# A change to a kernel

A Trainium2 kernel in Tile for eight cores. Each change is traced through the code before it is run; then its result is given, and at the end why.

## The reference

~~~python
import numpy as np
import jax
import jax.numpy as jnp
def _softmax(x, axis=-1):
    return jax.nn.softmax(x, axis=axis)
def _gelu(x):
    return jax.nn.gelu(x, approximate=True)
def _silu(x):
    return jax.nn.silu(x)
def _sigmoid(x):
    return jax.nn.sigmoid(x)
def _layernorm(x, axis=-1, eps=1e-05):
    m = jnp.mean(x, axis=axis, keepdims=True)
    v = jnp.var(x, axis=axis, keepdims=True)
    return (x - m) / jnp.sqrt(v + eps)
def _scatter_add(tgt, idx, src, axis=0):
    return tgt.at[idx].add(src)
def _segment_sum(src, seg, n):
    return jax.ops.segment_sum(src, seg, n)
kernel_name = 'mk_adj_preln_d2_adj_r2_cf1188'
def setup_float32(seed: int=0):
    np.random.seed(seed)
    _w = jnp.asarray
    def _rec_inputs():
        import jax
        import jax.numpy as jnp
        _gk = jax.random.key(0)
        x = 7.22e-05 + 1 * jax.random.normal(jax.random.fold_in(_gk, 1), (2048, 512), jnp.float32)
        _w = (1.0 + jnp.arange(2048, dtype=jnp.float32)) ** (-0.5)
        _w = _w / _w.mean()
        _pij = jnp.clip(0.00195312 * _w[:, None] * _w[None, :], 0.0, 1.0)
        _a = jax.random.uniform(jax.random.fold_in(_gk, 2), (2048, 2048)) < _pij
        _a = jnp.logical_or(_a, jnp.swapaxes(_a, -1, -2))
        _a = jnp.logical_or(_a, jnp.eye(2048, dtype=bool))
        _af = _a.astype(jnp.float32)
        _d = jnp.maximum(_af.sum(-1), 1.0) ** (-0.5)
        _af = _af * _d[..., :, None] * _d[..., None, :]
        adj = _af
        return (x, adj)
    x, adj = _rec_inputs()
    def _L0_gnn_setup():
        import jax, jax.numpy as jnp
        import numpy as np
        N = 4096
        D = 512
        def adjacent_mat(adj):
            adj = adj + jnp.eye(adj.shape[0], dtype=adj.dtype)
            deg = jnp.sum(adj, axis=1)
            dinv = jnp.where(deg > 0, deg ** (-0.5), 0.0).astype(adj.dtype)
            return dinv[:, None] * adj * dinv[None, :]
        key = jax.random.key(0)
        k1, k2 = jax.random.split(key)
        x = jax.random.normal(k1, (N, D), dtype=jnp.float32)
        Coefficient2 = 1e-08 * jnp.ones((N, N), dtype=jnp.float32)
        A = jax.random.uniform(k2, (N, N), dtype=jnp.float32)
        return {'x': x, 'Coefficient2': Coefficient2, 'A': A}
    _L0_gnn_all = _L0_gnn_setup()
    _L0_gnn_in = {k: v for k, v in _L0_gnn_all.items() if k in ()}
    del _L0_gnn_all
    def _L1_gnn_setup():
        import jax, jax.numpy as jnp
        import numpy as np
        ALPHA = 0.2
        NEG = -9000000000000000.0
        N, NFEAT, NHID, NHEADS = (2048, 512, 64, 8)
        EMB = NHID * NHEADS
        key = jax.random.key(0)
        ks = jax.random.split(key, 16)
        x = jax.random.normal(ks[0], (N, NFEAT), dtype=jnp.float32)
        adj = (jax.random.uniform(ks[1], (N, N)) < 0.01).astype(jnp.float32)
        adj = jnp.maximum(adj, jnp.eye(N, dtype=jnp.float32))
        s = 0.05
        W = jax.random.normal(ks[2], (NHEADS, NFEAT, NHID), dtype=jnp.float32) * s
        a1 = jax.random.normal(ks[3], (NHEADS, NHID), dtype=jnp.float32) * s
        a2 = jax.random.normal(ks[4], (NHEADS, NHID), dtype=jnp.float32) * s
        W1 = jax.random.normal(ks[5], (EMB // 2, EMB), dtype=jnp.float32) * s
        b1 = jnp.zeros((EMB // 2,), dtype=jnp.float32)
        W2 = jax.random.normal(ks[6], (NFEAT // 4, EMB // 2), dtype=jnp.float32) * s
        b2 = jnp.zeros((NFEAT // 4,), dtype=jnp.float32)
        W3 = jax.random.normal(ks[7], (NFEAT // 2, NFEAT // 4), dtype=jnp.float32) * s
        b3 = jnp.zeros((NFEAT // 2,), dtype=jnp.float32)
        W4 = jax.random.normal(ks[8], (NFEAT, NFEAT // 2), dtype=jnp.float32) * s
        b4 = jnp.zeros((NFEAT,), dtype=jnp.float32)
        return {'x': x, 'adj': adj, 'W': W, 'a1': a1, 'a2': a2, 'W1': W1, 'b1': b1, 'W2': W2, 'b2': b2, 'W3': W3, 'b3': b3, 'W4': W4, 'b4': b4}
    _L1_gnn_all = _L1_gnn_setup()
    _L1_gnn_in = {k: v for k, v in _L1_gnn_all.items() if k in ('W', 'a1', 'a2', 'W1', 'b1', 'W2', 'b2', 'W3', 'b3', 'W4', 'b4')}
    del _L1_gnn_all
    return {'x': x, 'adj': adj, 'L1_gnn_W': _L1_gnn_in['W'], 'L1_gnn_a1': _L1_gnn_in['a1'], 'L1_gnn_a2': _L1_gnn_in['a2'], 'L1_gnn_W1': _L1_gnn_in['W1'], 'L1_gnn_b1': _L1_gnn_in['b1'], 'L1_gnn_W2': _L1_gnn_in['W2'], 'L1_gnn_b2': _L1_gnn_in['b2'], 'L1_gnn_W3': _L1_gnn_in['W3'], 'L1_gnn_b3': _L1_gnn_in['b3'], 'L1_gnn_W4': _L1_gnn_in['W4'], 'L1_gnn_b4': _L1_gnn_in['b4']}
def reference_float32(x, adj, L1_gnn_W, L1_gnn_a1, L1_gnn_a2, L1_gnn_W1, L1_gnn_b1, L1_gnn_W2, L1_gnn_b2, L1_gnn_W3, L1_gnn_b3, L1_gnn_W4, L1_gnn_b4):
    import jax
    import jax.numpy as jnp
    def _L0_gnn_ref(x, Coefficient2, A):
        import jax, jax.numpy as jnp
        import numpy as np
        N = 4096
        D = 512
        def adjacent_mat(adj):
            adj = adj + jnp.eye(adj.shape[0], dtype=adj.dtype)
            deg = jnp.sum(adj, axis=1)
            dinv = jnp.where(deg > 0, deg ** (-0.5), 0.0).astype(adj.dtype)
            return dinv[:, None] * adj * dinv[None, :]
        A_c = jax.lax.stop_gradient(A)
        adj = adjacent_mat((A_c + A_c.T) * 0.5)
        y = Coefficient2 @ adj
        y = y @ x
        return y
    def _L1_gnn_ref(x, adj, W, a1, a2, W1, b1, W2, b2, W3, b3, W4, b4):
        import jax, jax.numpy as jnp
        import numpy as np
        ALPHA = 0.2
        NEG = -9000000000000000.0
        N, NFEAT, NHID, NHEADS = (2048, 512, 64, 8)
        EMB = NHID * NHEADS
        Wh = jnp.einsum('nf,hfd->hnd', x, W)
        e_src = jnp.einsum('hnd,hd->hn', Wh, a1)
        e_dst = jnp.einsum('hnd,hd->hn', Wh, a2)
        e = jax.nn.leaky_relu(e_src[:, :, None] + e_dst[:, None, :], ALPHA)
        e = jnp.where(adj[None] > 0, e, NEG)
        att = jax.nn.softmax(e, axis=-1)
        h = jnp.einsum('hnm,hmd->hnd', att, Wh)
        h = jax.nn.elu(h)
        enc = jnp.transpose(h, (1, 0, 2)).reshape(x.shape[0], -1)
        out = jax.nn.relu(enc @ W1.T + b1)
        out = jax.nn.relu(out @ W2.T + b2)
        out = jax.nn.relu(out @ W3.T + b3)
        out = out @ W4.T + b4
        return out
    h = jnp.maximum(_layernorm(x, axis=-1), 0.0)
    x = x + _L0_gnn_ref(h, adj, adj)
    h = jnp.maximum(_layernorm(x, axis=-1), 0.0)
    x = x + _L1_gnn_ref(h, adj, L1_gnn_W, L1_gnn_a1, L1_gnn_a2, L1_gnn_W1, L1_gnn_b1, L1_gnn_W2, L1_gnn_b2, L1_gnn_W3, L1_gnn_b3, L1_gnn_W4, L1_gnn_b4)
    return x
_drawn_inputs = setup_float32
def setup_float32(seed=0):
    import zlib
    import numpy as np
    out = dict(_drawn_inputs(seed))
    spreads = {'L1_gnn_b1': (0.0, 0.73),
     'L1_gnn_b2': (0.0, 0.377),
     'L1_gnn_b3': (0.0, 0.1),
     'L1_gnn_b4': (0.0, 0.1)}
    factors = {'L1_gnn_a1': 8.0, 'L1_gnn_a2': 8.0}
    for name, (base, spread) in spreads.items():
        noise = np.random.default_rng([zlib.crc32(name.encode()), seed]).standard_normal(out[name].shape)
        drawn = base * np.exp(spread * noise) if base else spread * noise
        out[name] = jnp.asarray(drawn.astype(out[name].dtype))
    for name, factor in factors.items():
        out[name] = (out[name] * factor).astype(out[name].dtype)
    return out
def setup_inputs():
    return {k: jnp.asarray(v).astype(jnp.bfloat16) for k, v in setup_float32(0).items()}
def reference(**inputs):
    out = reference_float32(**{k: v.astype(jnp.float32) for k, v in inputs.items()})
    return jax.tree.map(lambda v: v.astype(jnp.bfloat16), out)
~~~

## The kernel

This version passes the check below.

~~~python
import contextlib
from concourse.libnrt import PhysicalAddress, get_dma_mask_from_physical, logical_to_physical_core_id
from concourse import mybir
import concourse.bass as bass
BF = mybir.dt.bfloat16
F32 = mybir.dt.float32
ALU = mybir.AluOpType
AF = mybir.ActivationFunctionType
AX = mybir.AxisListType
GROUPS = [list(range(8))]
SPLIT = [(9, 12, 7)] * 3 + [(8, 12, 6), (8, 12, 5), (8, 12, 5)] + [(9, 12, 6)] * 2
KA, KB, KC = 8, 13, 12
I32 = mybir.dt.int32
BIG = 1e30
LIMIT = 60.0
NWARM = 11
def input_shard_spec():
    return {}
def kernel(tc, ins, outs):
    nc = tc.nc
    V, A, P, T = nc.vector, nc.scalar, nc.gpsimd, nc.tensor
    x, adj = ins["x"], ins["adj"]
    out = outs[0]
    A.preload_act_table_set("natural_log_exp_and_others")
    def gather(dst, src, i):
        inc = cc.remote_dma_broadcast_einops(dst, src, remote_sem=cc.sems[i], repeat="R p f -> S p R f")
        cc.wait_inc(cc.sems[i], inc, acquire=[dst])
    with contextlib.ExitStack() as es:
        sb = es.enter_context(tc.sbuf_pool(name="sb", bufs=1))
        pt = es.enter_context(tc.psum_pool(name="pt", bufs=2))
        pm = es.enter_context(tc.psum_pool(name="pm", bufs=3))
        pa = es.enter_context(tc.psum_pool(name="pa", bufs=3))
        ident = sb.tile([128, 128], BF, name="ident")
        onesf = sb.tile([128, 128], BF, name="onesf")
        P.memset(onesf[:], 1.0)
        P.affine_select(ident[:], onesf[:], pattern=[[-1, 128]], compare_op=ALU.is_equal, fill=0.0,
                        base=0, channel_multiplier=1)
        stat = sb.tile([128, 8, 4], F32, name="stat")
        zf0 = sb.tile([128, 4096], BF, name="zf0")
        zf1 = sb.tile([128, 4096], BF, name="zf1")
        zf1c = [zf1[:, c * 2048:(c + 1) * 2048].rearrange("p (r f) -> p r f", r=8) for c in range(2)]
        zf0c = [zf0[:, c * 2048:(c + 1) * 2048].rearrange("p (r f) -> p r f", r=8) for c in range(2)]
        dall = sb.tile([128, 8, 16], F32, name="dall")
        wst = [sb.tile([128, 8, 3, 2, 66], BF, name=f"wst{j}") for j in range(4)]
        cl = sb.tile([128, 8, 128], BF, name="cl")
        P.memset(cl[:], 0.0)
        P.memset(cl[0:16], 1.0)
        fin = [zf0[:].rearrange("p (r f) -> p r f", r=8), zf1[:].rearrange("p (r f) -> p r f", r=8)]
        cc = es.enter_context(tc.collective(replica_groups=GROUPS, sems=13,
                                            shared_outs=[stat[:], zf0[:], zf1[:], dall[:], cl[:], *(w[:] for w in wst)]))
        ET = mybir.EngineType
        es.enter_context(tc.manual_schedule(engines={ET.PE, ET.Activation, ET.DVE, ET.Pool}))
        zeros = sb.tile([128, 512], BF, name="zeros")
        V.memset(zeros[:], 0.0)
        brow = sb.tile([128, 2, 2, 128], BF, name="brow")
        P.memset(brow[:], 0.0)
        epst = sb.tile([128, 1], F32, name="epst")
        V.memset(epst[:], 1e-5)
        rr = sb.tile([128, 8, 256], BF, name="rr")
        V.memset(rr[:], 0.0)
        V.tensor_scalar(rr[0:8], ident[0:8, 0:8].unsqueeze(2).to_broadcast([8, 8, 256]), -1.0, None, op0=ALU.mult)
        sel = sb.tile([16, 8], BF, name="sel")
        P.tensor_tensor(sel[:], ident[0:16, 8:16], ident[0:16, 0:8], op=ALU.subtract)
        rsel = sb.tile([128, 4, 128], BF, name="rsel")
        P.memset(rsel[:], 0.0)
        P.tensor_copy(rsel[0:16], ident[0:16, 8:12].unsqueeze(2).to_broadcast([16, 4, 128]))
        r16 = sb.tile([128, 256], BF, name="r16")
        P.memset(r16[:], 0.0)
        sgn = sb.tile([16, 2], F32, name="sgn")
        P.memset(sgn[:, 0:1], -0.8)
        P.memset(sgn[0:8, 0:1], 0.0)
        identf = sb.tile([128, 128], F32, name="identf")
        P.tensor_copy(identf[:], ident[:])
        rd_ = nc.dram_tensor("rd_", (4, 256), BF)
        l0_cm = tc.sbuf_pool(name="l0", bufs=1)
        l0 = l0_cm.__enter__()
        row0 = nc.sync.partition_id() * 256
        arow = l0.tile([128, 2, 2048], BF, name="arow")
        acol = l0.tile([128, 16, 256], BF, name="acol")
        xo = sb.tile([128, 2, 512], BF, name="xo")
        xf = l0.tile([128, 16, 512], BF, name="xf")
        nc.sync.dma_start(out=xo[:], in_=x[bass.ds(row0, 256), :].rearrange("(t p) f -> p t f", p=128))
        for q in range(4):
            nc.sync.dma_start(out=arow[:, :, q * 512:(q + 1) * 512],
                              in_=adj[bass.ds(row0, 256), q * 512:(q + 1) * 512].rearrange("(t p) m -> p t m", p=128))
        for q in range(4):
            nc.sync.dma_start(out=acol[:, q * 4:(q + 1) * 4, :],
                              in_=adj[q * 512:(q + 1) * 512, bass.ds(row0, 256)].rearrange("(k p) n -> p k n", p=128))
        def load_x(lo, hi):
            nc.sync.dma_start(out=xf[:, lo:hi, :], in_=x[lo * 128:hi * 128, :].rearrange("(k p) f -> p k f", p=128))
        load_x(0, 4)
        load_x(4, 7)
        heat = pa.tile([128, 512], F32, name="heat", tag="acc")
        def warm(n):
            for _ in range(n):
                T.matmul(heat[:], lhsT=zeros[:, 0:128], rhs=zeros[:], start=True, stop=True, skip_group_check=True)
        warm(8)
        st = sb.tile([128, 2, 6], F32, name="st")
        mv = sb.tile([128, 2, 2], F32, name="mv")
        for t in range(2):
            V.bn_stats(st[:, t, :], xo[:, t, :])
            V.bn_aggr(mv[:, t, :], st[:, t, :])
        vare = sb.tile([128, 2], F32, name="vare")
        nmean = sb.tile([128, 2], F32, name="nmean")
        V.tensor_scalar(vare[:], mv[:, :, 1], 1e-5, None, op0=ALU.add)
        sqv = sb.tile([128, 2], F32, name="sqv")
        V.tensor_scalar(nmean[:], mv[:, :, 0], -1.0, None, op0=ALU.mult)
        rsum = sb.tile([128, 2, 5], F32, name="rsum")
        V.memset(rsum[:, :, 4:5], 1.0)
        junk = l0.tile([128, 2, 512], BF, name="junk")
        at = sb.tile([128, 16, 256], BF, name="at")
        sp = l0.tile([128, 16, 256], BF, name="sp")
        rs = sb.tile([128, 2], F32, name="rs")
        tps = []
        degp = pm.tile([128, 2], F32, name="degp", tag="mm")
        T.matmul(degp[:], lhsT=zeros[:, 0:128], rhs=zeros[:, 0:2], start=True, stop=False, skip_group_check=True)
        def sum_cols(q):
            for k in range(q * 4, q * 4 + 4):
                for t in range(2):
                    T.matmul(degp[:, t:t + 1], lhsT=acol[:, k, t * 128:(t + 1) * 128], rhs=onesf[:, 0:1], start=False,
                             stop=k == 15, skip_group_check=True)
        def sum_rows(q):
            A.activation(junk[:, 0, :], arow[:, 0, q * 512:(q + 1) * 512], AF.Copy, scale=0.5, accum_out=rsum[:, 0, q:q + 1])
            V.tensor_scalar(junk[:, 1, :], arow[:, 1, q * 512:(q + 1) * 512], 0.5, 0.0, op0=ALU.mult, op1=ALU.add,
                            accum_out=rsum[:, 1, q:q + 1])
        def turn(q):
            tps.append(pt.tile([128, 4, 256], BF, name="tp", tag="tp"))
            for kk in range(4):
                for t in range(2):
                    k = q * 4 + kk
                    T.transpose(tps[q][:, kk, t * 128:(t + 1) * 128], arow[:, t, k * 128:(k + 1) * 128], ident[:])
        def keep(eng, q):
            (eng.copy if eng is A else eng.tensor_copy)(at[:, q * 4:(q + 1) * 4, :], tps[q][:])
        def add_s(q):
            V.tensor_tensor(sp[:, q * 4:(q + 1) * 4, :], at[:, q * 4:(q + 1) * 4, :], acol[:, q * 4:(q + 1) * 4, :], op=ALU.add)
        sum_rows(0)
        turn(0)
        keep(A, 0)
        sum_rows(1)
        turn(1)
        keep(V, 1)
        sum_rows(2)
        sum_rows(3)
        turn(2)
        turn(3)
        for q in range(4):
            sum_cols(q)
        keep(A, 2)
        keep(V, 3)
        V.tensor_reduce(rs[:], rsum[:], axis=AX.X, op=ALU.add)
        A.activation(sqv[:], vare[:], AF.Ln)
        A.activation(sqv[:], sqv[:], AF.Exp, scale=0.5)
        add_s(0)
        add_s(1)
        warm(NWARM)
        deg = sb.tile([128, 2], F32, name="deg")
        qq_ = sb.tile([128, 2], F32, name="qq_")
        pay = sb.tile([128, 2, 2], F32, name="pay")
        dinv = sb.tile([128, 2], F32, name="dinv")
        dhal = sb.tile([128, 2], F32, name="dhal")
        V.scalar_tensor_tensor(deg[:], degp[:], 0.5, rs[:], op0=ALU.mult, op1=ALU.add)
        V.scalar_tensor_tensor(qq_[:], deg[:], 1e-30, vare[:], op0=ALU.max, op1=ALU.mult)
        add_s(2)
        A.activation(qq_[:], qq_[:], AF.Ln)
        A.activation(qq_[:], qq_[:], AF.Exp, scale=-0.5)
        V.scalar_tensor_tensor(pay[:, :, 0], deg[:], 0.0, qq_[:], op0=ALU.is_gt, op1=ALU.mult)
        V.tensor_mul(pay[:, :, 1], nmean[:], pay[:, :, 0])
        gather(stat[:], pay[:].rearrange("p t c -> p (t c)"), 0)
        for k in (7, 10, 13):
            V.tensor_copy(xf[:, k, 0:1], pay[:, 0, 0:1])
        add_s(3)
        load_x(7, 10)
        load_x(10, 13)
        load_x(13, 16)
        wsb = sb.tile([128, 4, 8, 64], BF, name="wsb")
        ab = sb.tile([128, 2, 512], BF, name="ab")
        w1 = sb.tile([128, 2, 512], BF, name="w1")
        w2 = sb.tile([128, 256], BF, name="w2")
        w3 = sb.tile([128, 2, 128], BF, name="w3")
        w4 = sb.tile([128, 4, 256], BF, name="w4")
        bb = sb.tile([128, 1], BF, name="bb")
        b4 = sb.tile([128, 512], BF, name="b4")
        for tl in (wsb[:, 0, 0, 0:1], wsb[:, 1, 0, 0:1], wsb[:, 2, 0, 0:1], wsb[:, 3, 0, 0:1], ab[:, 0, 0:1], ab[:, 1, 0:1],
                   w2[:, 0:1], w3[:, 0, 0:1]):
            P.tensor_copy(tl, pay[:, 0, 0:1])
        for i in range(2):
            nc.sync.dma_start(out=ab[:, i, :], in_=ins[f"L1_gnn_a{i + 1}"][:, :].flatten().partition_broadcast(128))
        for kt in range(4):
            nc.sync.dma_start(out=wsb[:, kt], in_=ins["L1_gnn_W"][:, kt * 128:(kt + 1) * 128, :].rearrange("h p d -> p h d"))
        nc.sync.dma_start(out=w2[:], in_=ins["L1_gnn_W2"][:, :])
        nc.sync.dma_start(out=w3[:], in_=ins["L1_gnn_W3"][:, :].rearrange("(t p) f -> p t f", p=128))
        go = l0.tile([128, 2, 512], BF, name="go")
        V.tensor_mul(dinv[:], sqv[:], pay[:, :, 0])
        V.tensor_scalar(dhal[:], dinv[:], 0.5, None, op0=ALU.mult)
        for t in range(2):
            P.tensor_scalar(go[:, t, :], xo[:, t, :], pay[:, t, 0:1], pay[:, t, 1:2], op0=ALU.mult, op1=ALU.add)
            P.tensor_scalar(go[:, t, :], go[:, t, :], 0.0, dinv[:, t:t + 1], op0=ALU.max, op1=ALU.mult)
        g = l0.tile([128, 16, 512], BF, name="g")
        for k in range(16):
            sc, bi = stat[:, k // 2, (k % 2) * 2:(k % 2) * 2 + 1], stat[:, k // 2, (k % 2) * 2 + 1:(k % 2) * 2 + 2]
            if k in (1, 3, 6, 8, 10, 12, 14):
                A.activation(g[:, k, :], xf[:, k, :], AF.Relu, bias=bi, scale=sc)
                continue
            eng = V
            eng.tensor_scalar(g[:, k, :], xf[:, k, :], sc, bi, op0=ALU.mult, op1=ALU.add)
            if k in (0, 2, 15):
                eng.tensor_scalar(g[:, k, :], g[:, k, :], 0.0, None, op0=ALU.max)
            elif k in (5, 9, 13):
                two = g[:, 4:6, :] if k == 5 else g[:, k - 2:k + 1:2, :]
                V.tensor_scalar(two, two, 0.0, None, op0=ALU.max)
        wa = sb.tile([128, 4, 2, 8], BF, name="wa")
        wt = l0.tile([128, 4, 2, 8, 64], BF, name="wt")
        waf = sb.tile([128, 4, 2, 8], F32, name="waf")
        def mul_wa(eng, i, c):
            eng.tensor_tensor(wt[:, c, i], wsb[:, c], ab[:, i, :].rearrange("p (h d) -> p h d", h=8), op=ALU.mult)
        def sum_wa(i, c):
            V.tensor_reduce(waf[:, c, i, :], wt[:, c, i], axis=AX.X, op=ALU.add)
        mask = sb.tile([128, 16, 256], BF, name="mask")
        mbias = sb.tile([128, 16 - KC, 256], BF, name="mbias")
        flip = sb.tile([128, KB - KA, 256], mybir.dt.uint16, name="flip")
        atg = at[:].rearrange("p (r t) n -> p t r n", t=2)
        zo = [l0.tile([128, 512], BF, name=f"zo{t}") for t in range(2)]
        zps = [pm.tile([128, 512], F32, name="zp", tag="mm") for t in range(2)]
        for t, k in [(t, k) for k in range(7) for t in range(2)] + [(t, k) for t in range(2) for k in range(7, 16)]:
            T.matmul(zps[t][:], lhsT=sp[:, k, t * 128:(t + 1) * 128], rhs=g[:, k, :], start=k == 0, stop=k == 15)
        mul_wa(P, 0, 0)
        for t in range(2):
            for c in range(2):
                cs = slice(c * 256, c * 256 + 256)
                V.scalar_tensor_tensor(zo[t][:, cs], zps[t][:, cs], dhal[:, t:t + 1], go[:, t, cs], op0=ALU.mult, op1=ALU.add)
                gather((zf1c if t else zf0c)[c], zo[t][:, cs], ((1, 10), (2, 12))[t][c])
            if t == 0:
                for c in range(1, 3):
                    mul_wa(P, 0, c)
                sum_wa(0, 0)
                V.tensor_scalar(flip[:], atg[:, 1, KA - 8:KB - 8], 0.0, 32768.0, op0=ALU.is_le, op1=ALU.mult)
            else:
                for tl in (w1[:, 0, 0:1], w4[:, 0, 0:1], bb[:], brow[0:1, 0, 0, 0:1], brow[0:1, 1, 0, 0:1], b4[:, 0:1]):
                    P.tensor_copy(tl, zo[1][0:tl.shape[0], 0:1])
                mul_wa(P, 0, 3)
                for c in range(4):
                    mul_wa(P, 1, c)
                nc.sync.dma_start(out=w1[:], in_=ins["L1_gnn_W1"][:, :].rearrange("(t p) f -> p t f", p=128))
                nc.sync.dma_start(out=b4[:], in_=ins["L1_gnn_b4"][:].partition_broadcast(128))
                nc.sync.dma_start(out=w4[:], in_=ins["L1_gnn_W4"][:, :].rearrange("(t p) f -> p t f", p=128))
                nc.sync.dma_start(out=bb[:], in_=ins["L1_gnn_b2"][:].rearrange("(t p) -> p t", p=128))
                nc.sync.dma_start(out=brow[0:1, 0], in_=ins["L1_gnn_b1"][:].rearrange("(x t p) -> x t p", x=1, p=128))
                nc.sync.dma_start(out=brow[0:1, 1], in_=ins["L1_gnn_b3"][:].rearrange("(x t p) -> x t p", x=1, p=128))
                sum_wa(0, 1)
                sum_wa(0, 2)
                V.tensor_scalar(mask[:].rearrange("p (t r) n -> p t r n", t=2), atg, 0.0, None, op0=ALU.is_gt)
                sum_wa(0, 3)
        V.tensor_copy(wa[:, :, 1], waf[:, :, 0])
        V.tensor_scalar(mbias[:], atg[:, 1, KC - 8:8], 0.0, -BIG, op0=ALU.is_le, op1=ALU.mult)
        for c in range(4):
            sum_wa(1, c)
        V.tensor_copy(wa[:, :, 0], waf[:, :, 1])
        bf32 = sb.tile([128, 1], F32, name="bf32")
        w1t = sb.tile([128, 4, 256], BF, name="w1t")
        w2t = sb.tile([128, 2, 128], BF, name="w2t")
        w3t = sb.tile([128, 256], BF, name="w3t")
        w4t = sb.tile([128, 2, 512], BF, name="w4t")
        tp = pt.tile([128, 4, 128], BF, name="tp2", tag="tp")
        for c in range(2):
            T.transpose(tp[:, c, :], w2[:, c * 128:(c + 1) * 128], ident[:])
            T.transpose(tp[:, 2 + c, :], w3[:, c, :], ident[:])
        A.copy(w2t[:], tp[:, 0:2, :])
        A.copy(w3t[:], tp[:, 2:4, :].rearrange("p a b -> p (a b)"))
        st2 = sb.tile([128, 2, 6], F32, name="st2")
        mv2 = sb.tile([128, 2, 2], F32, name="mv2")
        rs2 = sb.tile([128, 2], F32, name="rs2")
        nb2 = sb.tile([128, 2], F32, name="nb2")
        h2 = sb.tile([128, 2, 512], BF, name="h2")
        h2t = sb.tile([128, 4, 256], BF, name="h2t")
        yps = [pm.tile([128, 512], F32, name="yp", tag="mm") for t in range(2)]
        for t in range(2):
            T.matmul(yps[t][:], lhsT=ident[:], rhs=xo[:, t, :], start=True, stop=False, skip_group_check=True)
        for c in range(2):
            for t in range(2):
                for r in range(8):
                    T.matmul(yps[t][:, c * 256:c * 256 + 256], lhsT=at[:, r * 2, t * 128:(t + 1) * 128], rhs=zf0c[c][:, r, :],
                             start=False, stop=False, skip_group_check=True)
        for c in range(2):
            for t in range(2):
                for r in range(8):
                    T.matmul(yps[t][:, c * 256:c * 256 + 256], lhsT=at[:, r * 2 + 1, t * 128:(t + 1) * 128], rhs=zf1c[c][:, r, :],
                             start=False, stop=c == 1 and r == 7, skip_group_check=True)
        l0_cm.__exit__(None, None, None)
        at_cm = tc.sbuf_pool(name="att", bufs=1)
        ap_ = at_cm.__enter__()
        wk_cm = tc.sbuf_pool(name="wk", bufs=2)
        wk = wk_cm.__enter__()
        dpt = pm.tile([128, 288], F32, name="dp", tag="mm")
        dp = dpt[:, 0:32].rearrange("p (t h) -> p t h", t=2)
        dst = dpt[0:16, 32:288]
        wps = {}
        def make_d(t):
            for c in range(4):
                T.matmul(dp[:, t, :], lhsT=h2t[:, c, t * 128:(t + 1) * 128], rhs=wa[:, c].rearrange("p a h -> p (a h)"), start=c == 0, stop=c == 3)
        def make_w(g, t):
            if t == 0:
                wps[g] = (pm if g else pa).tile([128, 2, 2, 2, 64], F32, name="wp", tag="mm" if g else "acc")
            for j in range(2):
                for c in range(4):
                    T.matmul(wps[g][:, j, t].rearrange("p a d -> p (a d)"), lhsT=h2t[:, c, t * 128:(t + 1) * 128],
                             rhs=wsb[:, c, g * 4 + j * 2:g * 4 + j * 2 + 2].rearrange("p h d -> p (h d)"), start=c == 0, stop=c == 3)
        def ln_stats(t):
            V.bn_stats(st2[:, t, :], yps[t][:])
            V.bn_aggr(mv2[:, t, :], st2[:, t, :])
        def ln_scale(t):
            A.activation(rs2[:, t:t + 1], mv2[:, t, 1:2], AF.Ln, bias=epst[:, 0:1])
            A.activation(rs2[:, t:t + 1], rs2[:, t:t + 1], AF.Exp, scale=-0.5)
        def ln_turn(t, lo, hi, copy):
            hp = pt.tile([128, hi - lo, 128], BF, name=f"tph{hi - lo}", tag="tp")
            for c in range(lo, hi):
                T.transpose(hp[:, c - lo, :], h2[:, t, c * 128:(c + 1) * 128], ident[:])
            copy(h2t[:, lo:hi, t * 128:(t + 1) * 128], hp[:])
        w1p = pa.tile([128, 4, 256], BF, name="w1p", tag="acc")
        w4p = pa.tile([128, 2, 512], BF, name="w4p", tag="acc")
        for c in range(4):
            for t in range(2):
                T.transpose(w1p[:, c, t * 128:(t + 1) * 128], w1[:, t, c * 128:(c + 1) * 128], ident[:])
        ln_stats(0)
        V.tensor_scalar(nb2[:, 0:1], mv2[:, 0, 0:1], -1.0, None, op0=ALU.mult)
        A.activation(h2[:, 0, :], yps[0][:], AF.Relu, bias=nb2[:, 0:1])
        ln_stats(1)
        for c in range(2):
            V.tensor_scalar(h2[:, 1, c * 256:c * 256 + 256], yps[1][:, c * 256:c * 256 + 256], mv2[:, 1, 0:1], 0.0, op0=ALU.subtract, op1=ALU.max)
        ln_scale(0)
        for c in range(2):
            for t in range(4):
                T.transpose(w4p[:, c, t * 128:(t + 1) * 128], w4[:, t, c * 128:(c + 1) * 128], ident[:])
        ln_turn(0, 0, 4, A.copy)
        ln_scale(1)
        ln_turn(1, 0, 2, V.tensor_copy)
        ln_turn(1, 2, 4, V.tensor_copy)
        A.copy(w1t[:], w1p[:])
        make_d(0)
        make_d(1)
        flat = "p c n -> p (c n)"
        V.tensor_copy(w4t[:].rearrange(flat)[:, 0:256], w4p[:].rearrange(flat)[:, 0:256])
        make_w(0, 0)
        dso = sb.tile([128, 16, 2], F32, name="dso")
        vo = sb.tile([128, 2, 8], F32, name="vo")
        vr = sb.tile([128, 2, 8], F32, name="vr")
        co = sb.tile([128, 8], F32, name="co")
        clo = sb.tile([8, 128], BF, name="clo")
        rb = ap_.tile([128, 8, 256], BF, name="rb")
        c2 = ap_.tile([128, 16, 8, 2], BF, name="c2")
        negc = ap_.tile([128, 16, 8], F32, name="negc")
        who = ap_.tile([128, 4, 3, 2, 66], BF, name="who")
        def send_w(j):
            vj = vr[:, :, j * 2:j * 2 + 2].unsqueeze(3)
            V.tensor_tensor(who[:, j, 0:2, :, 0:64], wps[j // 2][:, j % 2], vj.to_broadcast([128, 2, 2, 64]), op=ALU.mult)
            (P if j else V).tensor_tensor(who[:, j, 2], who[:, j, 1], co[:, j * 2:j * 2 + 2].unsqueeze(2).to_broadcast([128, 2, 66]), op=ALU.mult)
            gather(wst[j][:].rearrange("p r t h d -> p r (t h d)"), who[:, j].rearrange("p t h d -> p (t h d)"), 4 + j)
        def make_rr(j):
            P.tensor_tensor(rr[0:16, 2 * j:2 * j + 2, :], r16[0:16].unsqueeze(1).to_broadcast([16, 2, 256]),
                            sel[:, 2 * j:2 * j + 2].unsqueeze(2).to_broadcast([16, 2, 256]), op=ALU.mult)
        V.tensor_tensor(dso[:].rearrange("p h t -> p t h"), dp, rs2[:].unsqueeze(2).to_broadcast([128, 2, 16]), op=ALU.mult)
        gather(dall[:], dso[:, 0:8].rearrange("p h t -> p (h t)"), 3)
        V.tensor_scalar(vo[:].rearrange("p t h -> p h t"), dso[:, 0:8], 60.0, -60.0, op0=ALU.min, op1=ALU.max)
        V.tensor_copy(w4t[:].rearrange(flat)[:, 256:1024], w4p[:].rearrange(flat)[:, 256:1024])
        for t in range(2):
            T.transpose(dst[:, t * 128:(t + 1) * 128], dso[:, :, t], identf[:])
        A.activation(vo[:], vo[:], AF.Exp, scale=0.2)
        A.activation(r16[0:16, :], dst, AF.Exp, scale=sgn[:, 0:1])
        A.activation(clo[:], dst[0:8, 128:256], AF.Exp, scale=0.8)
        gather(cl[0:8], clo[:], 11)
        make_rr(0)
        for h in range(2, 8):
            nc.sync.dma_start(out=rr[8 + h:9 + h, h, :], in_=r16[8 + h:9 + h, :])
        nc.sync.dma_start(out=rd_[:, :], in_=r16[12:16, :])
        nc.sync.dma_start(out=rb[:, 4:8, :].rearrange("p h n -> p (h n)"), in_=rd_[:, :].flatten().partition_broadcast(128))
        A.activation(co[:], dso[:, 0:8, 1], AF.Exp, scale=0.8)
        make_w(0, 1)
        rps = [pa.tile([128, 2, 256], F32, name="rp", tag="acc") for j in range(2)]
        for h in range(4):
            T.matmul(rps[h // 2][:, h % 2, :], lhsT=rsel[:, h, :], rhs=r16[:], start=True, stop=True, skip_group_check=True)
        V.tensor_tensor(vr[:], vo[:], rs2[:].unsqueeze(2).to_broadcast([128, 2, 8]), op=ALU.mult)
        for j in range(4):
            V.tensor_copy(who[:, j, 0:2, :, 64:66], vo[:, :, j * 2:j * 2 + 2].unsqueeze(3).to_broadcast([128, 2, 2, 2]))
        send_w(0)
        def make_c2(t, lo, hi):
            A.activation(c2[:, t * 8 + lo:t * 8 + hi], dall[:, lo:hi].rearrange("p r (h t) -> p r h t", t=2)[:, :, :, t].unsqueeze(3).to_broadcast([128, hi - lo, 8, 2]), AF.Exp, scale=0.8)
        make_c2(0, 0, 8)
        make_c2(1, 0, 1)
        A.copy(rb[:, 0, :], rps[0][:, 0, :])
        make_c2(1, 1, 8)
        A.activation(negc[:, KA:KB], c2[:, KA:KB, :, 0], AF.Copy, scale=-1.0)
        A.copy(rb[:, 1, :], rps[0][:, 1, :])
        enct = ap_.tile([128, 4, 256], BF, name="enct")
        accs, ens = {}, {}
        xms = {}
        def flip_r(h):
            lo, hi = SPLIT[h][:2]
            xms[h] = wk.tile([128, 4, 256], BF, name="xm")
            P.tensor_tensor(xms[h][:, 0:hi - lo].rearrange("p k n -> p (k n)").bitcast(I32).rearrange("p (k n) -> p k n", n=128),
                            rb[:, h, :].bitcast(I32).unsqueeze(1).to_broadcast([128, hi - lo, 128]),
                            flip[:, lo - KA:hi - KA].rearrange("p k n -> p (k n)").bitcast(I32).rearrange("p (k n) -> p k n", n=128), op=ALU.add)
        flip_r(0)
        qs = {}
        def head(h, ts=(0, 1), mid=None, late=None):
            j, b = h // 2, h % 2
            K1, K2, P1 = SPLIT[h]
            four = "p k (n two) -> p k n two"
            n = slice(ts[0] * 128, ts[-1] * 128 + 128)
            w = 128 * len(ts)
            sfx = "" if len(ts) == 2 else "h"
            xd = wk.tile([128, 9, 256], BF, name="xd")
            if ts[0] == 0:
                qs[h] = [wk.tile([128, m, 256], BF, name=f"q{i}", bufs=4) for i, m in enumerate((7, 3, 4, 4))]
            qd, qp, qc, qa = qs[h]
            V.tensor_tensor(xd[:, 0:K1, n].rearrange(four, two=2),
                            rb[:, h, n].unsqueeze(1).to_broadcast([128, K1, w]).rearrange(four, two=2),
                            c2[:, 0:K1, h, :].unsqueeze(2).to_broadcast([128, K1, w // 2, 2]), op=ALU.max)
            if mid:
                mid()
            V.tensor_tensor(qd[:, 0:P1, n], xd[:, 0:P1, n], mask[:, 0:P1, n], op=ALU.mult)
            def relus():
                for k in range(K1, K2):
                    A.activation(qc[:, k - K1, n], xms[h][:, k - K1, n], AF.Relu, bias=negc[:, k, h:h + 1])
            def ranks():
                for k in range(K2, 16, 512 // w):
                    g = min(512 // w, 16 - k)
                    gp = pt.tile([128, g, w], F32, name=f"gp{g}", tag="tp")
                    T.matmul(gp[:], lhsT=ident[:], rhs=mbias[:, k - KC:k - KC + g, n], start=True, stop=False, skip_group_check=True)
                    for i in range(g):
                        T.matmul(gp[:, i, :], lhsT=cl[:, k + i - 8, :], rhs=rr[:, h, n], start=False, stop=True, skip_group_check=True)
                    if late:
                        late()
                    A.activation(qa[:, k - K2:k - K2 + g, n], gp[:], AF.Relu)
            if h:
                relus()
            if h < 7 and ts[0] == 0:
                flip_r(h + 1)
            P.tensor_tensor(qp[:, 0:K1 - P1, n], xd[:, P1:K1, n], mask[:, P1:K1, n], op=ALU.mult)
            if h < 3:
                send_w(h + 1)
            ranks()
            if not h:
                relus()
            def mm(part):
                if b == 0 and part == 0:
                    accs[j, ts] = pa.tile([128, len(ts), 2, 65], F32, name="acc" + sfx, tag="acc")
                    T.matmul(accs[j, ts][:].rearrange("p t a d -> p (t a d)"), lhsT=zeros[:, 0:128], rhs=zeros[:, 0:130 * len(ts)],
                             start=True, stop=False, skip_group_check=True)
                acc = accs[j, ts]
                for t in ts if part == 0 else ():
                    for k in range(K1, 16):
                        T.matmul(acc[:, t - ts[0], b, :], lhsT=mask[:, k, t * 128:(t + 1) * 128], rhs=wst[j][:, k % 8, 2, b, 0:65],
                                 start=False, stop=False, skip_group_check=True)
                for t in ts:
                    for k in [*range(P1), *range(K1, 16)] if part == 0 else range(P1, K1):
                        q, i = (qd, k) if k < P1 else (qp, k - P1) if k < K1 else (qc, k - K1) if k < K2 else (qa, k - K2)
                        T.matmul(acc[:, t - ts[0], b, :], lhsT=q[:, i, t * 128:(t + 1) * 128], rhs=wst[j][:, k % 8, k // 8, b, 0:65],
                                 start=False, stop=k == K1 - 1, skip_group_check=True)
            return mm
        zzs, ees, zps_, ens, tps = {}, {}, {}, {}, {}
        far = sb.tile([128, 4], F32, name="far")
        bad = sb.tile([128, 1], BF, name="bad")
        flag = sb.tile([1, 1], mybir.dt.int32, name="flag")
        def check_range():
            V.tensor_reduce(far[:, 0:1], dall[:].rearrange("p r c -> p (r c)"), axis=AX.X, op=ALU.max, apply_absolute_value=True)
            V.tensor_reduce(far[:, 3:4], dso[:, 8:16].rearrange("p h t -> p (h t)"), axis=AX.X, op=ALU.max, apply_absolute_value=True)
        def check_rows():
            V.tensor_reduce(far[:, 1:2], accs[0, (0, 1)][:, :, 0, 64], axis=AX.X, op=ALU.min)
            V.tensor_scalar(far[:, 2:3], far[:, 1:2], 0.0, None, op0=ALU.is_le)
            V.tensor_tensor(far[:, 0:1], far[:, 0:1], far[:, 3:4], op=ALU.max)
            V.scalar_tensor_tensor(bad[:], far[:, 0:1], LIMIT, far[:, 2:3], op0=ALU.is_gt, op1=ALU.add)
        def sum_bad():
            fp = pm.tile([1, 1], F32, name="fp", tag="mm")
            T.matmul(fp[:], lhsT=onesf[:, 0:1], rhs=bad[:], start=True, stop=True)
            return fp
        def slow_attention(sl):
            onesl = sl.tile([128, 128], F32, name="onesl")
            diag = sl.tile([128, 4, 128], F32, name="diag")
            yes = sl.tile([128, 2048], BF, name="yes")
            no = sl.tile([128, 2048], BF, name="no")
            e = sl.tile([128, 2048], F32, name="e")
            pr = sl.tile([128, 2048], BF, name="pr")
            prt = sl.tile([128, 4, 128], BF, name="prt")
            iv = sl.tile([128, 8, 2, 8], F32, name="iv")
            top = sl.tile([128, 4], F32, name="top")
            zs = sl.tile([128, 64], F32, name="zs")
            es_ = sl.tile([128, 64], F32, name="es_")
            ens_ = sl.tile([128, 2, 64], BF, name="ens_")
            V.memset(onesl[:], 1.0)
            dv = dall[:].rearrange("p r (c t) -> p r t c", t=2)
            V.tensor_scalar(iv[:], dv, 60.0, -60.0, op0=ALU.min, op1=ALU.max)
            A.activation(iv[:], iv[:], AF.Exp, scale=-0.2)
            for t in range(2):
                for q in range(4):
                    mp = pt.tile([128, 4, 128], BF, name="mkp", tag="tp")
                    for kk in range(4):
                        T.transpose(mp[:, kk], mask[:, q * 4 + kk, t * 128:t * 128 + 128], ident[:])
                    V.tensor_copy(yes[:, q * 512:q * 512 + 512], mp[:].rearrange("p a m -> p (a m)"))
                V.tensor_scalar(no[:], yes[:], 1.0, 9e15, op0=ALU.subtract, op1=ALU.mult)
                for h in range(8):
                    j, b = h // 2, h % 2
                    for q in range(4):
                        ep = pt.tile([128, 512], F32, name="ep", tag="tp")
                        for kk in range(4):
                            i = q * 4 + kk
                            V.tensor_scalar(diag[:, kk], identf[:], dv[:, i % 8, i // 8, h:h + 1], None, op0=ALU.mult)
                        T.matmul(ep[:], lhsT=onesl[:], rhs=diag[:].rearrange("p a m -> p (a m)"), start=True, stop=True)
                        V.tensor_scalar(e[:, q * 512:q * 512 + 512], ep[:], dso[:, 8 + h, t:t + 1], None, op0=ALU.add)
                    V.scalar_tensor_tensor(e[:], e[:], 0.2, e[:], op0=ALU.mult, op1=ALU.max)
                    V.tensor_tensor(e[:], e[:], yes[:], op=ALU.mult)
                    V.tensor_tensor(e[:], e[:], no[:], op=ALU.add)
                    V.tensor_reduce(top[:, 0:1], e[:], axis=AX.X, op=ALU.max)
                    V.tensor_scalar(e[:], e[:], top[:, 0:1], None, op0=ALU.subtract)
                    A.activation(pr[:], e[:], AF.Exp, accum_out=top[:, 1:2])
                    zp = pt.tile([128, 64], F32, name="zps", tag="tp")
                    for q in range(4):
                        pp = pt.tile([128, 4, 128], BF, name="pp", tag="tp")
                        for kk in range(4):
                            i = q * 4 + kk
                            T.transpose(pp[:, kk], pr[:, i * 128:i * 128 + 128], ident[:])
                            V.tensor_scalar(prt[:, kk], pp[:, kk], iv[:, i % 8, i // 8, h:h + 1], None, op0=ALU.mult)
                            T.matmul(zp[:], lhsT=prt[:, kk], rhs=wst[j][:, i % 8, i // 8, b, 0:64], start=i == 0, stop=i == 15)
                    V.reciprocal(top[:, 2:3], top[:, 1:2])
                    V.tensor_scalar(zs[:], zp[:], top[:, 2:3], None, op0=ALU.mult)
                    V.tensor_scalar(es_[:], zs[:], 0.0, None, op0=ALU.min)
                    A.activation(es_[:], es_[:], AF.Exp)
                    V.scalar_tensor_tensor(ens_[:, b], es_[:], -1.0, zs[:], op0=ALU.add, op1=ALU.max)
                    if b:
                        pe_ = pt.tile([128, 128], BF, name="pe_", tag="tp")
                        T.transpose(pe_[:], ens_[:].rearrange("p a d -> p (a d)"), ident[:])
                        A.copy(enct[:, j, t * 128:t * 128 + 128], pe_[:])
            for t in range(2):
                if t:
                    new_banks(t)
                for j in range(4):
                    add_w1(j, t)
        def norm_a(j):
            acc = accs[j, (0, 1)]
            rd = wk.tile([128, 2, 2], F32, name="rd")
            zz = zzs[j] = wk.tile([128, 2, 2, 64], F32, name="zz")
            ees[j] = wk.tile([128, 2, 2, 64], F32, name="ee")
            zps_[j] = wk.tile([128, 2, 2, 64], F32, name="zp2")
            V.reciprocal(rd[:], acc[:, :, :, 64])
            yield
            V.tensor_tensor(zz[:], acc[:, :, :, 0:64], rd[:].unsqueeze(3).to_broadcast([128, 2, 2, 64]), op=ALU.mult)
            yield
            V.tensor_scalar(zps_[j][:], zz[:], 0.0, -1.0, op0=ALU.max, op1=ALU.add)
        def norm_b(j):
            A.activation(ees[j][:], zzs[j][:], AF.Exp)
        def norm_c(j):
            en = ens[j, (0, 1)] = wk.tile([128, 2, 2, 64], BF, name="en2")
            V.scalar_tensor_tensor(en[:], ees[j][:], 1.0, zps_[j][:], op0=ALU.min, op1=ALU.add)
        def last_a(ts):
            acc = accs[3, ts]
            rd = wk.tile([128, 2], F32, name="rd1")
            zz = zzs[3, ts] = wk.tile([128, 2, 64], F32, name="zz1")
            zp = wk.tile([128, 2, 64], F32, name="zp1")
            ee = wk.tile([128, 2, 64], F32, name="ee1")
            en = ens[3, ts] = wk.tile([128, 1, 2, 64], BF, name="en1")
            V.reciprocal(rd[:], acc[:, 0, :, 64])
            V.tensor_tensor(zz[:], acc[:, 0, :, 0:64], rd[:].unsqueeze(2).to_broadcast([128, 2, 64]), op=ALU.mult)
            A.activation(ee[:], zz[:], AF.Exp)
            V.tensor_scalar(zp[:], zz[:], 0.0, -1.0, op0=ALU.max, op1=ALU.add)
            return lambda: V.scalar_tensor_tensor(en[:, 0], ee[:], 1.0, zp[:], op0=ALU.min, op1=ALU.add)
        def norm_d(j, ts=(0, 1)):
            tp = tps[j, ts] = (pm if len(ts) == 2 else pt).tile([128, 128 * len(ts)], BF, name=f"tpe{len(ts)}", tag="mm" if len(ts) == 2 else "tp")
            for i in range(len(ts)):
                T.transpose(tp[:, i * 128:(i + 1) * 128], ens[j, ts][:, i].rearrange("p a d -> p (a d)"), ident[:])
        def norm_e(j, ts=(0, 1), copy=A.copy):
            copy(enct[:, j, ts[0] * 128:ts[-1] * 128 + 128], tps[j, ts][:])
        def add_bias(ps, i):
            T.matmul(ps[:].rearrange("p a n -> p (a n)"), lhsT=zeros[:, 0:128], rhs=zeros[:, 0:256], start=True, stop=False, skip_group_check=True)
            for o in range(2):
                T.matmul(ps[:, o, :], lhsT=brow[:, i, o, :], rhs=onesf[:], start=False, stop=False, skip_group_check=True)
        o1p, o3p = {}, {}
        def new_banks(t):
            o1p[t] = pa.tile([128, 2, 128], F32, name=f"o1p{t}", tag="acc")
            add_bias(o1p[t], 0)
        def new_bank3(t):
            o3p[t] = (pa if t else pm).tile([128, 2, 128], F32, name=f"o3p{t}", tag="acc" if t else "mm")
            add_bias(o3p[t], 1)
        def add_w1(j, t):
            for o in range(2):
                T.matmul(o1p[t][:, o, :], lhsT=w1t[:, j, o * 128:(o + 1) * 128], rhs=enct[:, j, t * 128:(t + 1) * 128],
                         start=False, stop=j == 3, skip_group_check=True)
        ta, tb = (0,), (1,)
        o1 = ap_.tile([128, 2, 2, 128], BF, name="o1")
        o2 = ap_.tile([128, 2, 128], BF, name="o2")
        o3 = ap_.tile([128, 2, 2, 128], BF, name="o3")
        mms, nrm = {}, {}
        def step(j):
            if j not in nrm:
                nrm[j] = norm_a(j)
            next(nrm[j], None)
        for h in range(6):
            if h == 5:
                norm_b(0)
            mms[h] = head(h, mid={4: lambda: step(0), 5: lambda: norm_c(0)}.get(h))
            if h == 0:
                make_w(1, 0)
                make_w(1, 1)
                A.copy(rb[:, 2:4, :], rps[1][:])
                V.tensor_copy(bf32[:], bb[:])
            elif h == 1:
                for t in range(2):
                    T.matmul(yps[t][:], lhsT=ident[:], rhs=b4[:], start=False, stop=True, skip_group_check=True)
            elif h == 2:
                check_range()
            if h >= 2:
                mms[h - 2](1)
            if h == 3:
                step(0)
            elif h == 4:
                step(0)
                check_rows()
            elif h == 5:
                fp = sum_bad()
                V.tensor_copy(flag[:], fp[:])
                step(1)
            if h >= 1:
                mms[h - 1](0)
        norm_d(0)
        mms[6, 0] = head(6, ta, mid=lambda: step(1), late=lambda: norm_b(1))
        norm_e(0)
        step(1)
        mms[4](1)
        mms[5](0)
        mms[7, 0] = head(7, ta, mid=lambda: norm_c(1))
        unsafe = nc.values_load(flag[:], engines=[ET.PE, ET.Activation, ET.DVE], min_val=0, max_val=256)
        mms[5](1)
        step(2)
        mms[6, 0](0)
        norm_d(1)
        norm_e(1)
        mms[6, 1] = head(6, tb, mid=lambda: step(2), late=lambda: norm_b(2))
        step(2)
        mms[6, 0](1)
        mms[7, 0](0)
        mms[7, 0](1)
        def last_ta():
            last_c = last_a(ta)
            norm_c(2)
            last_c()
        def turn_ta():
            mms[6, 1](0)
            new_banks(0)
            norm_d(2)
            mms[6, 1](1)
            norm_d(3, ta)
            norm_e(3, ta, V.tensor_copy)
            norm_e(2, copy=V.tensor_copy)
        mms[7, 1] = head(7, tb, mid=last_ta, late=turn_ta)
        def relu(dst, src, bias=None):
            A.activation(dst, src, AF.Relu, **({} if bias is None else {"bias": bias}))
        def keep_warm(n):
            for _ in range(n):
                T.matmul(heat2[0][:], lhsT=zeros[:, 0:128], rhs=zeros[:], start=True, stop=True, skip_group_check=True)
        heat2 = []
        def mlp(t, n=0):
            if t:
                relu(o1[:, t], o1p[t][:])
            else:
                V.tensor_scalar(o1[:, t], o1p[t][:], 0.0, None, op0=ALU.max)
            keep_warm(n)
            yield
            o2p = pt.tile([128, 128], F32, name="o2p", tag="tp")
            for c in range(2):
                T.matmul(o2p[:], lhsT=w2t[:, c, :], rhs=o1[:, t, c, :], start=c == 0, stop=c == 1)
            relu(o2[:, t], o2p[:], bf32[:, 0:1])
            new_bank3(t)
            keep_warm(n)
            yield
            for o in range(2):
                T.matmul(o3p[t][:, o, :], lhsT=w3t[:, o * 128:(o + 1) * 128], rhs=o2[:, t, :], start=False, stop=True, skip_group_check=True)
            relu(o3[:, t], o3p[t][:])
            keep_warm(n)
            yield
            for c in range(2):
                T.matmul(yps[t][:], lhsT=o3[:, t, c, :], rhs=w4t[:, c, :], start=False, stop=c == 1, skip_group_check=True)
            if t:
                A.copy(fin[t][:, 0, :], yps[t][:])
            else:
                V.tensor_copy(fin[t][:, 0, :], yps[t][:])
        def usual_end():
            for j in (0, 1, 3, 2):
                add_w1(j, 0)
            m0 = mlp(0)
            next(m0)
            mms[7, 1](0)
            mms[7, 1](1)
            next(m0)
            last_c = last_a(tb)
            next(m0)
            last_c()
            new_banks(1)
            for j in range(3):
                add_w1(j, 1)
            norm_d(3, tb)
            norm_e(3, tb)
            for _ in m0:
                pass
            add_w1(3, 1)
            heat2.append(pt.tile([128, 512], F32, name="heat2", tag="tp"))
            for _ in mlp(1, 1):
                pass
        with tc.If(unsafe == 0, preferred_fallthrough_block=True) as usual:
            usual_end()
        with usual.Else():
            with tc.sbuf_pool(name="sl", bufs=1) as sl:
                slow_attention(sl)
            for t in range(2):
                for _ in mlp(t):
                    pass
        wk_cm.__exit__(None, None, None)
        orow = out[:, :].rearrange("(r t p) f -> p r t f", p=128, t=2)
        nc.sync.dma_start(out=orow[:, 0, 0, :], in_=fin[0][:, 0, :])
        for arm in tc.SwitchCoreId([ET.Pool], n=128):
            node, here, rank = arm.node_id_4, int(arm) % 128, arm.logical % 8
            def physical(r):
                return logical_to_physical_core_id(arm.logical - rank + r, node, trn_type="TRN2")
            root = PhysicalAddress.from_phys(physical(0), node_id=node)
            for t in range(2):
                if rank:
                    cc.remote_dma(fin[t][:, rank, :], fin[t][:, 0, :], remote_sem=cc.sems[8 + t], pid=root.pnc, routing_id=root.rid,
                                  dma_engine_mask=get_dma_mask_from_physical(here, physical(0)))
                else:
                    inc = sum(get_dma_mask_from_physical(physical(r), here).bit_count() for r in range(1, 8))
                    cc.wait_inc(cc.sems[8 + t], inc, acquire=[fin[t][:, 1:8, :]])
        nc.sync.dma_start(out=orow[:, 1:8, 0, :], in_=fin[0][:, 1:8, :])
        nc.sync.dma_start(out=orow[:, 0, 1, :], in_=fin[1][:, 0, :])
        nc.sync.dma_start(out=orow[:, 1:8, 1, :], in_=fin[1][:, 1:8, :])
        at_cm.__exit__(None, None, None)
~~~

## The check

Each version is built for the chip and then run in the instruction-level simulator with its race detector on. The run must end, and the outputs must be finite and agree with the reference within bounds. A version can fail by a data race, a semaphore race, a deadlock, NaN or inf, wrong values, a read of memory that it has not written, or a refusal by the build. The simulator fills memory that was never written with NaN and refuses most reads of bytes that still belong to an earlier tile. Tile gives a tile its slot at its first write; tiles of one tag take their slots in the order in which the code first writes them, while other ready work may be reordered; a deadlock over slots is found when the kernel is built.

## Change 1, to the kernel above

~~~diff
--- before.py
+++ after.py
@@ -568,9 +568,8 @@
         def norm_e(j, ts=(0, 1), copy=A.copy):
             copy(enct[:, j, ts[0] * 128:ts[-1] * 128 + 128], tps[j, ts][:])
         def add_bias(ps, i):
-            T.matmul(ps[:].rearrange("p a n -> p (a n)"), lhsT=zeros[:, 0:128], rhs=zeros[:, 0:256], start=True, stop=False, skip_group_check=True)
             for o in range(2):
-                T.matmul(ps[:, o, :], lhsT=brow[:, i, o, :], rhs=onesf[:], start=False, stop=False, skip_group_check=True)
+                T.matmul(ps[:, o, :], lhsT=brow[:, i, o, :], rhs=onesf[:], start=True, stop=False, skip_group_check=True)
         o1p, o3p = {}, {}
         def new_banks(t):
             o1p[t] = pa.tile([128, 2, 128], F32, name=f"o1p{t}", tag="acc")
@@ -689,11 +688,12 @@
             mms[7, 1](1)
             next(m0)
             last_c = last_a(tb)
+            new_banks(1)
+            add_w1(0, 1)
             next(m0)
             last_c()
-            new_banks(1)
-            for j in range(3):
-                add_w1(j, 1)
+            add_w1(1, 1)
+            add_w1(2, 1)
             norm_d(3, tb)
             norm_e(3, tb)
             for _ in m0:
~~~

### Trace

1. The hunks.
   - `add_bias`: the zeros matmul over all 256 columns with `start=True` is removed, and the two bias matmuls go from `start=False` to `start=True`. It touches `o1p[0]`, `o1p[1]` (tag "acc" of `pa`) and `o3p[0]`, `o3p[1]` (tag "mm" of `pm`, then "acc").
   - `usual_end`: `new_banks(1)` and `add_w1(0, 1)` move ahead of the third `next(m0)`; `add_w1(1, 1)` and `add_w1(2, 1)` stay after `last_c()`. It touches the "acc" slots, `enct` and the PE queue order.

2. Geometry of the changed tiles. `pa.tile([128, 2, 128], F32, ...)` is 2 × 128 × 4 = 1024 bytes per partition, inside one 2 KiB bank. `ps[:, 0, :]` is bytes 0–511 and `ps[:, 1, :]` bytes 512–1023 of that same bank. Both outputs cover 128 partitions, hence all four quadrants.

3. Operands of the bias matmuls. `brow[:, i, o, :]` is [128, 128], zeroed by `P.memset(brow[:], 0.0)` with row 0 loaded by DMA; `onesf[:]` is [128, 128] of 1.0. The product puts the bias of output feature p in partition p over 128 columns. Both operands are bf16 in SBUF and the output is fp32 in PSUM. The shapes are unchanged, and the operands are legal.

4. Does the second `start=True` disturb the first half? The Trainium skill's PSUM page states that such a matmul clears the written-bits, not the data, over the whole 2 KiB bank on the quadrants it writes. By hand for `o1p[0]`:
   - o=0, start: all bits of the bank clear; columns 0–127 take b1[0:128] and their bits are set.
   - o=1, start: all bits clear again, columns 0–127 included; columns 128–255 take b1[128:256] and their bits are set.
   
   The result is bias data in both halves, with the bits clear on the first half.

5. What does the next matmul do there? `add_w1(0, 0)` runs `T.matmul(o1p[t][:, o, :], ... start=False, stop=j == 3, ...)`.
   - j=0, o=0: bits clear, so it overwrites; b1[0:128] is lost and the bits become set.
   - j=0, o=1: bits set, so it adds onto b1[128:256].
   - j=1, then 3, then 2: both halves accumulate.
   
   Half 0 ends as W1·enc without its bias, and half 1 is right. Nothing between `new_banks(0)` and `add_w1` restores the bits: other tiles live in other banks. The finding stands for `o1p[1]` too.

6. The same for `o3p[t]`: `new_bank3(t)` leaves the first half's bits clear, then `T.matmul(o3p[t][:, o, :], lhsT=w3t..., start=False, stop=True, ...)` overwrites at o=0 and adds at o=1. b3[0:128] is lost.

7. Would anything raise an error before the values are compared? `skip_group_check=True` is on every one of these matmuls, so the group check is off for them. All bytes read by `relu` and `V.tensor_scalar(o1[:, t], ...)` are written: 256 columns, both halves. The numbers stay finite.

8. Is the loss large enough to matter? `spreads` gives `'L1_gnn_b1': (0.0, 0.73)` and b3 a spread of 0.1; W1..W4 are scaled by 0.05. Losing 128 entries of about 0.73 shifts o2 by roughly 0.05 × sqrt(128) × 0.4, about 0.2. That is comparable with b2 at 0.377. Through W3 it is about 0.1 in o3, joined by the lost b3 of 0.1, and through W4 several hundredths up to 0.1 in the output, on every row. The values of `out` are of order 1. The bounds are not printed, but this is systematic and well above bf16 rounding.

9. Second hunk, slots. The "acc" tiles come in the order `accs[3, ta]`, `accs[3, tb]`, `o1p0`, `o1p1`, over `bufs=3`. `o1p1` takes the slot of `accs[3, ta]`, whose last readers are in `last_a(ta)`, run by `last_ta` as the `mid` of the last head. That is before `usual_end`, so the earlier allocation waits on nothing ahead of it on PE. `o3p1` takes the slot of `o1p1`, read by the first `relu` of `mlp(1)`, still earlier in the code. No cycle.

10. Second hunk, data. `add_w1(0, 1)` reads `enct[:, 0, 128:256]`, written by `norm_e(0)` before head 7. j=1 is written by `norm_e(1)`, j=2 by `norm_e(2, ...)` in `turn_ta`, and j=3 by `norm_e(3, tb)` before `add_w1(3, 1)`. The interposed w3 matmuls hit `o3p[0]` in another bank, so the open group in `o1p[1]` keeps its bits. Closed.

11. Forecast. The reordering is harmless. The second `start=True` in `add_bias` drops half of b1 and half of b3 on every schedule and every core, with finite results and no error from the machine. Wrong values are expected; the only doubt is whether the unseen bounds are wide enough to absorb them.

Verdict before the run: it gives wrong values (chance of passing: 5 in 100).

### Result

The version gave wrong values.

~~~text
AssertionError: relative error 6.482137e-02 > 2e-2
assert 0.06482136923798343 < 0.02
~~~

## Trying a fix

Steps 4 to 6 found this: with `start=True` at both o, o=1 clears o=0's written-bits, and the next accumulation drops half of b1 and b3. Hence relative error 6.482137e-02 against the bound 2e-2. Only the first bias matmul of each bank may start.

~~~diff
--- before.py
+++ after.py
@@ -570,5 +570,5 @@
         def add_bias(ps, i):
             for o in range(2):
-                T.matmul(ps[:, o, :], lhsT=brow[:, i, o, :], rhs=onesf[:], start=True, stop=False, skip_group_check=True)
+                T.matmul(ps[:, o, :], lhsT=brow[:, i, o, :], rhs=onesf[:], start=o == 0, stop=False, skip_group_check=True)
         o1p, o3p = {}, {}
         def new_banks(t):
~~~

At o=0 the start clears the whole bank's bits and writes columns 0-127; at o=1 the bits of columns 128-255 are clear, so that bias overwrites stale data and sets them. Every later matmul in `add_w1` and the w3 loop then adds. Tiles, slots and operands stay the same. The remaining risk is a fault in the moved `new_banks(1)` that the wrong values hid; steps 9 and 10 argue against one. Chance of passing: 95 in 100.

The patched version passed the check.

The pass confirms that `start=o == 0` restores both halves of the bias; the patched version was not run on a chip. The patch cures the fault. It adds no order and gives up nothing of the change: the zeros matmul stays out and the reordering stays in. `add_bias` serves `o1p` and `o3p` alike, so no second place needs mending. The reordering was never run alone.

## Why change 1 failed

The deciding rule is on the Trainium skill's PSUM page: a start matmul clears the written-bits, not the data, of the whole 2 KiB bank on the quadrants it writes, and a later matmul without start overwrites where a bit is clear.

Before the change, the zeros matmul started once over all 256 columns and set their bits, and everything after it only added. A chip would be harmed too: the page gives this as measured behaviour with no error raised.

The trace in hindsight. The forecast was right, and steps 4 to 6 decided it.

Step 9's order of the "acc" tiles holds. Only an even head creates `accs`, under `if b == 0 and part == 0`, so `accs[3, tb]` is first written by `mms[6, 1](0)` in `turn_ta`, just before `new_banks(0)` writes `o1p0`.

The result settles step 8's open doubt: the bounds do not absorb the loss. Step 8's magnitudes were partly estimates. The patched version keeps the second hunk's reordering and passes, so no deadlock came from it.

To carry over. When a clearing matmul over a whole PSUM tile is replaced by start flags on its column slices, check whether the slices share a bank and quadrants and whether later matmuls accumulate onto them. Where both hold, only the first matmul there may start until those sums are finished.
